# A change to a kernel

A Trainium2 kernel in Tile for eight cores. Each change is traced through the code before it is run; then its result is given, and at the end why.

## The inputs

From the reference program:

~~~python
kernel_name = 'mk_audio_tower_d2_tok_audfeat1024_r4_413e8f'
~~~

The reference program's inputs, by name, type and shape, before any split over the cores:

~~~text
x: bfloat16 [8, 128, 256]
L0_tok_W: bfloat16 [256, 128]
L0_tok_b: bfloat16 [256]
L0_attn_Wq: bfloat16 [256, 256]
L0_attn_Wk: bfloat16 [256, 256]
L0_attn_Wv: bfloat16 [256, 256]
L0_attn_Wo: bfloat16 [256, 256]
L0_attn_bo: bfloat16 [256]
L0_ffn_gate_w: bfloat16 [8, 256]
L0_ffn_gate_b: bfloat16 [8]
L0_ffn_w1: bfloat16 [8, 256, 1024]
L0_ffn_b1: bfloat16 [8, 1024]
L0_ffn_w2: bfloat16 [8, 1024, 256]
L0_ffn_b2: bfloat16 [8, 256]
L1_attn_ln_gamma: bfloat16 [256]
L1_attn_ln_beta: bfloat16 [256]
L1_attn_Wq: bfloat16 [256, 256]
L1_attn_bq: bfloat16 [256]
L1_attn_Wk: bfloat16 [256, 256]
L1_attn_bk: bfloat16 [256]
L1_attn_Wv: bfloat16 [256, 256]
L1_attn_bv: bfloat16 [256]
L1_attn_Wo: bfloat16 [256, 256]
L1_attn_bo: bfloat16 [256]
L1_attn_mu: bfloat16 [1, 1, 1, 1]
L1_ffn_weight: bfloat16 [256, 256]
L1_ffn_bias: bfloat16 [256]
~~~

## The kernel

This version passes the check below. Parts that the changes do not touch are left out, as marked.

~~~python
import contextlib
import itertools
import concourse.bass as bass
import concourse.tile as tile
from concourse import mybir
from concourse.kernels.custom_comms.operand import get_peer_info
from concourse.libnrt import ArmIdentity
F32 = mybir.dt.float32
BF = mybir.dt.bfloat16
F16 = mybir.dt.float16
I16 = mybir.dt.int16
I32 = mybir.dt.int32
ACT = mybir.ActivationFunctionType
ALU = mybir.AluOpType
AX = mybir.AxisListType
D = 256
T = 256
H = 16
E = 8
HID = 1024
LIMIT = 60.0
LN_EXP_SET = "natural_log_exp_and_others"
SIGMOID_SET = "sigmoid_and_others"
def input_shard_spec():
    return {"x": (("core_a", "core_b", "hbm"), None, None)}
def kernel(tc, ins, outs):
    nc = tc.nc
    groups = [list(range(8))]
    out = outs[0]
    with contextlib.ExitStack() as es:
        cp = es.enter_context(tc.sbuf_pool(name="const", bufs=1))
        wk = es.enter_context(tc.sbuf_pool(name="work", bufs=2))
        pa = es.enter_context(tc.psum_pool(name="pa", bufs=3))
        pn = es.enter_context(tc.psum_pool(name="pn", bufs=2))
        psc = es.enter_context(tc.psum_pool(name="psc", bufs=3))
        def PA(shape, dt=F32, name="pA"):
            return pa.tile(shape, dt, tag="A", name=name)
        def PN(shape, dt=F32, name="pN"):
            return pn.tile(shape, dt, tag="N", name=name)
        def PS(shape, dt=F32, name="pS"):
            return psc.tile(shape, dt, tag="S", name=name)
        kept = {}
        def ct(shape, dt, name):
            if name not in kept:
                kept[name] = cp.tile(shape, dt, name=name)
            return kept[name]
        x_sb = cp.tile([128, T], BF, name="x_sb")
        nc.sync.dma_start(out=x_sb[:], in_=ins["x"][0, :, :])
        tokw = cp.tile([128, 2, 128], BF, name="tokw")
        nc.scalar.dma_start(out=tokw[:], in_=ins["L0_tok_W"][:, :].rearrange("(c p) k -> p c k", p=128))
        raw = {}
        def load_w(nm, eng):
            t = cp.tile([128, 2, D], BF, name="raw_" + nm)
            eng.dma_start(out=t[:], in_=ins[nm][:, :].rearrange("(c p) k -> p c k", p=128))
            raw[nm] = t
        load_w("L0_attn_Wk", nc.sync)
        tokb = cp.tile([1, D], BF, name="tokb")
# ... lines 58 to 60 left out
        def load(shape, src, name):
            t = cp.tile(shape, BF, name=name)
            nc.sync.dma_start(out=t[:], in_=src)
            return t
        w1 = []
        w2 = []
        def load_expert(e):
            w1.append(load([128, 2, HID], ins["L0_ffn_w1"][e, :, :].rearrange("(c p) h -> p c h", p=128), f"w1_{e}"))
            w2.append(load([128, 8, D], ins["L0_ffn_w2"][e, :, :].rearrange("(c p) o -> p c o", p=128), f"w2_{e}"))
# ... lines 70 to 74 left out
        tb2 = cp.tile([2, D], BF, name="tb2")
# ... lines 76 to 87 left out
        vrows = cp.tile([10, 128], BF, name="vrows")
# ... lines 89 to 98 left out
        idb = cp.tile([128, 128], BF, name="idb")
# ... lines 100 to 102 left out
        idf = cp.tile([128, 128], F32, name="idf")
        nc.gpsimd.tensor_copy(idf[:], idb[:])
        dec = cp.tile([128, T], F32, name="dec")
        nc.vector.memset(dec[:], 0.9)
        eps1 = cp.tile([128, 1], F32, name="eps1")
        nc.vector.memset(eps1[:], 1e-5)
        eps2 = cp.tile([128, 1], F32, name="eps2")
        nc.vector.memset(eps2[:], 1e-11)
        eps400 = cp.tile([128, 1], F32, name="eps400")
        nc.vector.memset(eps400[:], 400.0 * 1e-5)
        ones1 = cp.tile([1, 128], BF, name="ones1")
        nc.vector.memset(ones1[:], 1.0)
        twenty2 = cp.tile([2, 128], BF, name="twenty2")
        nc.vector.memset(twenty2[:], 20.0)
        twenty = cp.tile([1, 128], BF, name="twenty")
        nc.vector.memset(twenty[:], 20.0)
        def zeros(shape, name, eng):
            t = cp.tile(shape, BF, name=name)
            n = 1
            for s in shape[1:]:
                n *= s
            eng.memset(t[:].bitcast(F32), 0.0)
            return t
        cmask = cp.tile([128, 128], BF, name="cmask")
        nc.gpsimd.memset(cmask[:], 1.0)
        nc.gpsimd.affine_select(out=cmask[:], in_=cmask[:], compare_op=ALU.is_ge, fill=0.0, base=0,
                                pattern=[[1, 128]], channel_multiplier=-1)
        par = cp.tile([128, 2], F32, name="par")
        nc.gpsimd.memset(par[:], 0.0)
        for j in range(4):
            nc.gpsimd.memset(par[32 * j:32 * j + 16, 0:1], 1.0)
        nc.gpsimd.tensor_scalar(par[:, 1:2], par[:, 0:1], -1.0, 1.0, ALU.mult, ALU.add)
        vext = [[cp.tile([128, H, 17], BF, name=f"vext{i}{t}") for t in range(2)] for i in range(2)]
        for i in range(2):
            for t in range(2):
                nc.gpsimd.memset(vext[i][t][:, :, 16:17], 1.0)
        hsel = cp.tile([128, 8], F32, name="hsel")
# ... lines 140 to 147 left out
        onesb = cp.tile([128, 128], BF, name="onesb")
        nc.gpsimd.memset(onesb[:], 1.0)
        hselb = cp.tile([128, 8], BF, name="hselb")
        nc.gpsimd.tensor_copy(hselb[:], hsel[:])
        ones8 = cp.tile([8, 1], F32, name="ones8")
        nc.gpsimd.memset(ones8[:], 1.0)
        mrow = cp.tile([128, 1], F32, name="mrow")
        nc.gpsimd.tensor_copy(mrow[:], idf[:, 16:17])
        for j in range(1, 4):
            nc.gpsimd.tensor_tensor(mrow[:], mrow[:], idf[:, 32 * j + 16:32 * j + 17], ALU.add)
        ones1f = cp.tile([1, 128], F32, name="ones1f")
        nc.gpsimd.memset(ones1f[:], 1.0)
        x10 = wk.tile([128, 2], F32, name="x10")
        nc.vector.tensor_scalar(x10[:, 0:1], x_sb[:, 0:1], 10.0, None, ALU.mult)
        nc.vector.tensor_scalar(x10[:, 1:2], x_sb[:, T - 1:T], 10.0, None, ALU.mult)
        zf = wk.tile([128, T], F32, name="zf", bufs=1)
        zb = wk.tile([128, T], F32, name="zb", bufs=1)
        z = [wk.tile([128, 128], BF, name=f"z{t}", bufs=1) for t in range(2)]
        nc.vector.tensor_tensor_scan(zb[:, ::-1], dec[:], x_sb[:, ::-1], x10[:, 1:2], ALU.mult, ALU.add)
        for t in range(2):
            a, b = 128 * t, 128 * (t + 1)
            with tc.issue_after(half.ins) if t else contextlib.nullcontext():
                nc.vector.tensor_tensor_scan(zf[:, a:b], dec[:, a:b], x_sb[:, a:b], zf[:, 127:128] if t else x10[:, 0:1],
                                             ALU.mult, ALU.add)
            half = nc.vector.tensor_tensor(z[t][:], zf[:, a:b], zb[:, a:b], ALU.add)
        tokwT = cp.tile([128, D], BF, name="tokwT")
        ps = PA([128, 2, 128], BF)
        for c in range(2):
            turned = nc.tensor.transpose(ps[:, c, :], tokw[:, c, :], idb[:])
        nc.scalar.copy(tokwT[:], ps[:].rearrange("p c k -> p (c k)"))
        def run(gen):
            for _ in gen:
                pass
        def chain(*gens):
            for g in gens:
                yield from g
        def wT(*a, **kw):
            run(wT2(*a, **kw))
        def wT2(nm, dst, eng, pad=False, scale=None, pool=PS):
            r = raw[nm]
            ps = pool([128, 2, D], BF, name="psw")
# ... lines 189 to 192 left out
            if pad:
                d, s = dst[:, :, :, 0:16], ps[:].rearrange("p k (h d) -> p k h d", d=16)
            else:
                d, s = dst[:], ps[:]
            if eng is nc.vector:
                nc.vector.tensor_scalar(d, s, 1.0 if scale is None else scale, None, ALU.mult)
# ... lines 199 to 202 left out
        last_evac = [None]
        def evac(eng, dst, src):
            if eng is nc.vector:
                last_evac[0] = nc.vector.tensor_copy(dst, src)
            else:
                last_evac[0] = nc.scalar.copy(dst, src)
        def norm(t, src, e_scale, e_bias, box, dt=BF, after=(), after_ln=(), after_xn=()):
            st = wk.tile([128, 6], F32, name=f"st{t}")
            mv = wk.tile([128, 2], F32, name=f"mv{t}")
            with contextlib.ExitStack() as order:
                for i in after:
                    order.enter_context(tc.issue_after(i.ins))
                nc.vector.bn_stats(out=st[:], in_=src)
            box["aggr"] = marks["aggr"] = nc.vector.bn_aggr(out=mv[:], in_=st[:])
            rs = wk.tile([128, 1], F32, name=f"rs{t}")
            rl = wk.tile([128, 1], F32, name=f"rl{t}")
            with contextlib.ExitStack() as order:
                for i in after_ln:
                    order.enter_context(tc.issue_after(i.ins))
                nc.scalar.activation(rl[:], mv[:, 1:2], ACT.Ln, bias=e_bias, scale=e_scale)
            box["rs"] = marks["rs"] = nc.scalar.activation(rs[:], rl[:], ACT.Exp, scale=-0.5)
            yield
            xn = wk.tile([128, D], dt, name=f"xn{t}_{dt}")
            with contextlib.ExitStack() as order:
                for get in after_xn:
                    order.enter_context(tc.issue_after(get().ins))
                marks["xn"] = nc.vector.tensor_scalar(xn[:], src, mv[:, 0:1], rs[:], ALU.subtract, ALU.mult)
            box["xn"] = xn
            yield
        def flip(xn, dst, eng):
            ps = PS([128, 2, 128], BF, name="psx")
            for c in range(2):
                marks["flip"] = nc.tensor.transpose(ps[:, c, :], xn[:, c * 128:(c + 1) * 128], idb[:])
            evac(eng, dst[:], ps[:])
            return last_evac[0]
        def values(li, t, xT, wv, eng):
            pv = (PN if (li, t) == (1, 0) else PA)([128, D], name="pv")
            for k in range(2):
                nc.tensor.matmul(pv[:], lhsT=xT[:, k, :], rhs=wv[:, k, :], start=(k == 0), stop=(k == 1))
            dst, src = vext[li][t][:, :, 0:16], pv[:].rearrange("p (h d) -> p h d", d=16)
            if li == 0:
                nc.scalar.mul(dst, src, 20.0)
            else:
                evac(eng, dst, src)
        def project(li, t, xT, wq, wk_, wv, bq, bk):
            q = ct([128, 2, 128], BF, f"q{li}{t}")
# ... lines 249 to 267 left out
            if bq is None:
                nc.scalar.copy(q[:], pq[:])
                for pr in range(2):
                    marks["k"] = nc.vector.tensor_scalar(k2[pr][:], pk[:], par[:, pr:pr + 1], None, ALU.mult)
            else:
                for c in range(2):
                    nc.scalar.activation(q[:, c, :], pq[:, c, :], ACT.Identity, bias=bq[:, c:c + 1])
                for c in range(2):
                    for pr in range(2):
                        nc.vector.tensor_scalar(k2[pr][:, c, :], pk[:, c, :], bk[:, c:c + 1], par[:, pr:pr + 1], ALU.add, ALU.mult)
            yield
            if (li, t) == (1, 0):
                values(li, t, xT, wv, nc.vector)
                yield
        def score_pair(q, k2, jp, both=None):
            s = [next(both)([128, 4, 128], name="sc") for b in range(2)] if both else \
                [PS([128, 4, 128], name=f"s{b}") for b in range(2)]
            for c in range(2):
                for pr in range(2):
                    for b in range(2):
                        r = 32 * (2 * jp + b)
                        marks["sc"] = nc.tensor.matmul(s[b][:, 2 * c + pr, :], lhsT=k2[pr][r:r + 32, c, :], rhs=q[r:r + 32, c, :],
                                         start=True, stop=True)
            return s, [[2 * (4 * (i // 2) + 2 * jp + b) + i % 2 for i in range(4)] for b in range(2)]
        def score_pair_padded(q, k, jp):
            s = [PS([128, 4, 128], name=f"s{b}") for b in range(2)]
            for g in range(4):
                for b in range(2):
                    r = 32 * (2 * jp + b)
                    nc.tensor.matmul(s[b][:, g, :], lhsT=k[r:r + 32, g, :], rhs=q[r:r + 32, g, :], start=True, stop=True)
            return s, [[4 * g + 2 * jp + b for g in range(4)] for b in range(2)]
        marks = {}
        def after(name):
            return tc.issue_after(marks[name].ins) if name else contextlib.nullcontext()
        class Attend:
            def __init__(self, li, t, num=None):
                self.li, self.t = li, t
                self.num = PN([128, H, 17], name=f"num{t}") if num is None else num
                self.first = True
            def add(self, heads, kt, p):
                for i, hh in enumerate(heads):
                    self.last = nc.tensor.matmul(self.num[:, hh, :], lhsT=p[:, i, :], rhs=vext[self.li][kt][:, hh, :],
                                                 start=self.first, stop=True, skip_group_check=True)
                    self.first = False
        def block0(att, pair, kt, late=nc.gpsimd, hold=0, behind=False):
            done = []
            for jp in range(2):
                with contextlib.ExitStack() as order:
                    if behind:
                        order.enter_context(tc.issue_after(marks["mm"].ins))
                    s, heads = pair(kt, att.t, jp)
                for b in range(2):
# ... lines 320 to 328 left out
            for i, (heads, p) in enumerate(done):
                with after("mm" if att.t else None):
                    att.add(heads, kt, p)
                if hold:
                    yield
        def residual(h, bo, name):
            po = PA([128, D], name=name)
            for i in range(2):
                nc.tensor.matmul(po[:], lhsT=idb[:], rhs=h[i][:], start=i == 0, stop=False)
            marks["res"] = nc.tensor.matmul(po[:], lhsT=ones1[:], rhs=bo[:], start=False, stop=False)
            return po
        def halves(h, name):
            hl = [wk.tile([128, D], BF, name=f"{name}{i}", bufs=1) for i in range(2)]
            nc.gpsimd.tensor_copy(hl[0][:], h[:])
            nc.gpsimd.tensor_tensor(hl[1][:], h[:], hl[0][:], ALU.subtract)
            return hl
        def residual0():
            po = PN([128, D], name="po0")
            nc.tensor.matmul(po[:], lhsT=twenty2[:], rhs=tb2[:], start=True, stop=False)
            nc.tensor.matmul(po[:], lhsT=z[0][:], rhs=tokwT[:], start=False, stop=False)
            return po
        def attn_output(t, h, att, wo, bo, hn, eng, pool=PN, into=None):
            rr = wk.tile([128, H, 1], F32, name=f"rr{t}")
            aN = wk.tile([128, H, 16], BF, name=f"aN{t}")
            aT = wk.tile([128, 2, 128], BF, name=f"aT{t}")
            nc.vector.reciprocal(rr[:], att.num[:, :, 16:17])
            marks["aN"] = nc.vector.tensor_tensor(aN[:], att.num[:, :, 0:16], rr[:].to_broadcast([128, H, 16]), ALU.mult)
            yield
            po = pool([128, D], name=f"po{t}") if into is None else into[0]
            pt = PS([128, 2, 128], BF, name="paT")
            for c in range(2):
                marks["T"] = nc.tensor.transpose(pt[:, c, :], aN[:].rearrange("p h d -> p (h d)")[:, c * 128:(c + 1) * 128], idb[:])
            with after("stat" if (att.li, t) == (1, 1) else None):
                evac(eng, aT[:], pt[:])
            if into is None:
                with after("mm" if (att.li, t) == (0, 1) else None):
                    nc.tensor.matmul(po[:], lhsT=(ones1 if att.li else twenty)[:], rhs=bo[:], start=True, stop=False)
            yield
            for c in range(2):
                marks["wo"] = nc.tensor.matmul(po[:], lhsT=aT[:, c, :], rhs=wo[:, c, :], start=False, stop=(c == 1))
            if into is None:
                if att.li:
                    nc.vector.tensor_tensor(hn[:], po[:], h[:], ALU.add)
                else:
                    nc.vector.scalar_tensor_tensor(hn[:], po[:], 0.05, h[:], ALU.mult, ALU.add)
            yield
        wq0 = cp.tile([128, 2, D], BF, name="wq0")
        wk0 = cp.tile([128, 2, D], BF, name="wk0")
        wv0 = cp.tile([128, 2, D], BF, name="wv0")
        wo0 = cp.tile([128, 2, D], BF, name="wo0")
        gwT = cp.tile([128, 2, E], BF, name="gwT")
        b1T = cp.tile([128, 64], F32, name="b1T")
        h0 = [cp.tile([128, D], F32, name=f"h0_{t}") for t in range(2)]
        xT0 = [cp.tile([128, 2, 128], BF, name=f"xT0_{t}") for t in range(2)]
        def enter0(t, box, after=(), after_ln=(), after_xn=()):
            yield from norm(t, ph[t][:], 1.0, eps400[:], box, after=after, after_ln=after_ln, after_xn=after_xn)
            box["flip"] = flip(box["xn"], xT0[t], nc.vector)
            yield
            yield from project(0, t, xT0[t], wq0, wk0, wv0, None, None)
        def rest0(t):
            values(0, t, xT0[t], wv0, nc.scalar)
            yield
        def prep_l0():
            ps = PA([128, 2, E], BF)
            for c in range(2):
                nc.tensor.transpose(ps[:, c, :], gw[:, c * 128:(c + 1) * 128], idb[0:8, 0:8])
            nc.vector.tensor_copy(gwT[:], ps[:])
            yield
            ps = PA([128, 64], BF)
            nc.tensor.transpose(ps[:], b1r[:], idb[0:64, 0:64])
            nc.vector.tensor_copy(b1T[:], ps[:])
            yield
        def safe_pairs():
            wqp = cp.tile([128, 2, H, 32], BF, name="wqp")
            wkp = cp.tile([128, 2, H, 32], BF, name="wkp")
# ... lines 404 to 408 left out
            qs = [cp.tile([128, 4, 128], BF, name=f"qS{t}") for t in range(2)]
            ks = [cp.tile([128, 4, 128], BF, name=f"kS{t}") for t in range(2)]
            qm = [cp.tile([128, 4, 128], BF, name=f"qM{t}") for t in range(2)]
            for t in range(2):
                for w, d in ((wqf, qs[t]), (wkf, ks[t])):
# ... lines 414 to 420 left out
                    else:
                        nc.vector.tensor_scalar(d[:], ps[:], mrow[:], None, ALU.add)
            for t in range(2):
                m = wk.tile([128, 2, 4, 4], F32, name="m")
                for kt in range(t + 1):
                    for jp in range(2):
                        s = [PS([128, 4, 128], name=f"s{b}") for b in range(2)]
                        for b in range(2):
# ... lines 429 to 431 left out
                            for g in range(4):
                                nc.tensor.matmul(s[b][:, g, :], lhsT=qs[t][r:r + 32, g, :], rhs=ks[kt][r:r + 32, g, :],
                                                 start=kt != t, stop=True, skip_group_check=True)
                            nc.vector.tensor_reduce(m[:, kt, :, 2 * jp + b], s[b][:], AX.X, ALU.max)
                if t == 1:
                    nc.vector.tensor_tensor(m[:, 0, :, :], m[:, 0, :, :], m[:, 1, :, :], ALU.max)
                msel = cp.tile([128, 4, 4, 32], BF, name=f"msel{t}")
                nc.vector.memset(msel[:], 0.0)
# ... lines 440 to 447 left out
                nc.scalar.copy(qm[t][:], ps[:])
            return lambda kt, t, jp: score_pair_padded(qm[t], ks[kt], jp)
        flag = cp.tile([1, 1], I32, name="flag")
        sqs = []
        def squares():
            for t in range(2):
                for i, nm in ((0, f"q0{t}"), (1, f"k0{t}0"), (1, f"k0{t}1")):
                    sq = wk.tile([128, 2, 128], BF, name="sq", bufs=6)
                    nc.gpsimd.tensor_tensor(sq[:], kept[nm][:], kept[nm][:], ALU.mult)
                    sqs.append((t, i, sq))
            yield
        def bound():
            nrm = wk.tile([8, 2, 2], F32, name="nrm", bufs=1)
            tops = []
            for i in range(2):
                pn_ = (PS if i == 0 else PA)([8, 2, 2, 128], name="pn")
                first = True
                for t in range(2):
                    for sq in [q for u, j, q in sqs if (u, j) == (t, i)]:
                        for c in range(2):
                            marks["pn"] = nc.tensor.matmul(pn_[:, c, t, :], lhsT=hselb[:], rhs=sq[:, c, :], start=first,
                                                           stop=True, skip_group_check=True)
                            first = False
                tops.append(pn_)
            for i in range(2):
                nc.vector.tensor_reduce(nrm[:, i, :], tops[i][:].rearrange("h c t n -> h c (t n)"), AX.X, ALU.max)
                yield
            over = wk.tile([8, 2], F32, name="over", bufs=1)
# ... lines 476 to 484 left out
        xTm = [cp.tile([128, 2, 128], BF, name=f"xTm{t}") for t in range(2)]
        gate = [cp.tile([128, E], F32, name=f"gate{t}") for t in range(2)]
        acc = [cp.tile([128, D], F32, name=f"acc{t}") for t in range(2)]
        h1 = [cp.tile([128, D], F32, name=f"h1_{t}") for t in range(2)]
        def gating(t):
            box = {}
            if t == 0:
                yield from norm(t, po0[0][:], 1.0, eps400[:], box)
            else:
                yield from norm(t, h1[t][:], 1.0, eps1[:], box)
            flip(box["xn"], xTm[t], nc.vector)
            if t == 0:
                with after("xn"):
                    nc.scalar.mul(h1[0][:], po0[0][:], 0.05)
            yield
        def gates(t):
# ... lines 501 to 504 left out
            lg = wk.tile([128, E], F32, name=f"lg{t}")
            top = wk.tile([128, 8], F32, name=f"top{t}")
            nm = wk.tile([128, 1], F32, name=f"nm{t}")
            ssum = wk.tile([128, 1], F32, name=f"ssum{t}")
            nc.vector.tensor_tensor(lg[:], pl[:], gb[:], ALU.add)
            nc.vector.max(out=top[:], in_=lg[:])
            nc.vector.tensor_scalar(nm[:], top[:, 0:1], -1.0, None, ALU.mult)
            nc.scalar.activation(gate[t][:], lg[:], ACT.Exp, bias=nm[:], accum_out=ssum[:])
            yield
            nc.vector.reciprocal(ssum[:], ssum[:])
            nc.vector.tensor_scalar(lg[:], lg[:], top[:, 1:2], ssum[:], ALU.is_ge, ALU.mult)
            nc.vector.tensor_tensor(gate[t][:], gate[t][:], lg[:], ALU.mult)
            yield
            if t:
                yield
                yield
            gTp = PS([8, 128], name="gTp")
            nc.tensor.transpose(gTp[:], gate[t][:], idf[:])
            gT = wk.tile([8, 128], BF, name=f"gT{t}")
            nc.vector.tensor_copy(gT[:], gTp[:])
            yield
            pb2 = PS([128, D], name="pb2")
            nc.tensor.matmul(pb2[:], lhsT=gT[:], rhs=b2[:], start=True, stop=True)
            nc.vector.tensor_tensor(acc[t][:], pb2[:], h1[t][:], ALU.add)
            yield
        def experts(items, ahead, bg, quiet=0, pace=1):
            def step():
                if i0 >= quiet:
                    for _ in range(pace):
                        next(bg, None)
            def second(e, t, hT):
                py = PA([128, D], name="py")
                for c in range(8):
                    marks["py"] = nc.tensor.matmul(py[:], lhsT=hT[c // 4][:, c % 4, :], rhs=w2[e][:, c, :], start=(c == 0), stop=(c == 7))
                marks["acc"] = nc.vector.scalar_tensor_tensor(acc[t][:], py[:], gate[t][:, e:e + 1], acc[t][:], ALU.mult, ALU.add)
            prev = None
            for i0, (e, t) in enumerate(items):
                hT = [wk.tile([128, 4, 128], BF, name=f"hT{i}") for i in range(2)]
                for i in range(2):
                    phid = PA([128, 4, 128], name="phid")
                    for c4 in range(4):
                        c = 4 * i + c4
                        for k in range(2):
                            marks["mm"] = nc.tensor.matmul(phid[:, c4, :], lhsT=w1[e][:, k, c * 128:(c + 1) * 128], rhs=xTm[t][:, k, :],
                                             start=(k == 0), stop=(k == 1))
                    o = e * 8 + 4 * i
                    if i == 0:
                        for c4 in range(4):
                            nc.scalar.activation(hT[i][:, c4, :], phid[:, c4, :], ACT.Relu, bias=b1T[:, o + c4:o + c4 + 1])
                    else:
                        nc.vector.tensor_tensor(hT[i][:], phid[:], b1T[:, o:o + 4].unsqueeze(2).to_broadcast([128, 4, 128]),
                                                ALU.add)
                        nc.vector.tensor_scalar(hT[i][:], hT[i][:], 0.0, None, ALU.max)
                    step()
                if prev is None:
                    run(ahead)
                else:
                    second(*prev)
                    step()
                prev = (e, t, hT)
            second(*prev)
        wq1 = cp.tile([128, 2, D], BF, name="wq1")
        wk1 = cp.tile([128, 2, D], BF, name="wk1")
        wv1 = cp.tile([128, 2, D], BF, name="wv1")
        wo1 = cp.tile([128, 2, D], BF, name="wo1")
        wf1 = cp.tile([128, 2, D], BF, name="wf1")
        def prep0():
            for nm, w in (("L1_attn_Wo", wo1), ("L1_ffn_weight", wf1)):
                wT(nm, w, nc.scalar)
                yield
        def quant(dst, src, sc, shp, name, scaled=None):
            a = wk.tile(shp, F16, name="qa" + name, bufs=1)
            m = wk.tile(shp, F16, name="qm" + name, bufs=1)
            if scaled is None:
                nc.vector.tensor_scalar(a[:], src, sc, 448.0, ALU.mult, ALU.min)
            else:
                nc.vector.tensor_scalar(a[:], scaled, 448.0, -448.0, ALU.min, ALU.max)
            yield
            nc.vector.tensor_scalar(m[:].bitcast(I16), a[:].bitcast(I16), 0x7C00, None, ALU.bitwise_and)
            yield
            nc.vector.tensor_scalar(m[:], m[:], 2.0 ** -6, 192.0, ALU.max, ALU.mult)
            yield
            if scaled is None:
                nc.vector.scalar_tensor_tensor(a[:], a[:], -448.0, m[:], ALU.max, ALU.add)
            else:
                nc.vector.tensor_tensor(a[:], a[:], m[:], ALU.add)
            yield
            nc.vector.tensor_tensor(dst, a[:], m[:], ALU.subtract)
            yield
        prep = {}
        def prep1():
            vcp = PS([128, 10], BF)
            nc.tensor.transpose(vcp[:], vrows[:], idb[0:10, 0:10])
            vc = cp.tile([128, 10], F32, name="vc")
            nc.vector.tensor_copy(vc[:], vcp[:])
            yield
            yield
            betab = cp.tile([128, 2], BF, name="betab")
            nc.vector.tensor_copy(betab[:], vc[:, 2:4])
            nmuf = cp.tile([128, 1], F32, name="nmuf")
            nc.vector.tensor_scalar(nmuf[:], nmu[:], -1.0, None, ALU.mult)
            prep["nmuf"] = nmuf
            yield
            yield
            pc = PS([128, 3, 2], name="pc")
            for i, w in enumerate((wq1, wk1, wv1)):
                for c in range(2):
                    for k in range(2):
                        nc.tensor.matmul(pc[:, i, c:c + 1], lhsT=w[:, k, c * 128:(c + 1) * 128], rhs=betab[:, k:k + 1],
                                         start=(k == 0), stop=(k == 1))
            bcol = cp.tile([128, 3, 2], F32, name="bcol")
            nc.vector.tensor_tensor(bcol[:], pc[:], vc[:, 4:10].rearrange("p (i c) -> p i c", c=2), ALU.add)
            nc.vector.tensor_scalar(bcol[:, 0, :], bcol[:, 0, :], 0.25, None, ALU.mult)
            prep["bcol"] = bcol
            bk1 = cp.tile([128, 2], F32, name="bk1")
            nc.vector.tensor_scalar(bk1[:], bcol[:, 1, :], par[:, 1:2], None, ALU.mult)
            prep["bk1"] = bk1
            yield
            vbb = cp.tile([128, 2], BF, name="vbb")
            nc.vector.tensor_copy(vbb[:], bcol[:, 2, :])
            yield
            yield
            pr = PS([1, D], name="pr")
            for c in range(2):
                nc.tensor.matmul(pr[:], lhsT=vbb[:, c:c + 1], rhs=wo1[:, c, :], start=(c == 0), stop=(c == 1))
            bo1b = cp.tile([1, D], BF, name="bo1b")
            nc.vector.tensor_tensor(bo1b[:], pr[:], bo1[:], ALU.add)
            prep["bo1"] = bo1b
            yield
            for k in range(2):
                nc.gpsimd.tensor_scalar(wq1[:, k, :], wq1[:, k, :], vc[:, k:k + 1], 0.25, ALU.mult, ALU.mult)
                nc.gpsimd.tensor_scalar(wk1[:, k, :], wk1[:, k, :], vc[:, k:k + 1], 1.0, ALU.mult, ALU.mult)
                nc.gpsimd.tensor_scalar(wv1[:, k, :], wv1[:, k, :], vc[:, k:k + 1], 1.0, ALU.mult, ALU.mult)
            yield
        def prep2():
            bdg = cp.tile([128, 4, 128], BF, name="bdg")
            for i in range(4):
                nc.gpsimd.tensor_scalar(bdg[:, i, :], idb[:], prep["bcol"][:, i // 2, i % 2:i % 2 + 1], None, ALU.mult)
            prep["bdg"] = bdg
            wf = raw["L1_ffn_weight"]
            am = wk.tile([128, 1], F32, name="am")
            with after("acc"):
                nc.vector.tensor_reduce(am[:], wf[:], AX.XY, ALU.max, apply_absolute_value=True)
            yield
            yield
            pt = PS([128, 128], name="pt")
            nc.tensor.matmul(pt[:], lhsT=am[:].to_broadcast([128, 128]), rhs=idf[:], start=True, stop=True)
            wscb = cp.tile([128, 2], F32, name="wscb")
            nc.vector.tensor_reduce(wscb[:, 0:1], pt[:], AX.X, ALU.max)
            nc.vector.tensor_scalar(wscb[:, 0:1], wscb[:, 0:1], 1e-12, None, ALU.max)
            nc.vector.reciprocal(wscb[:, 0:1], wscb[:, 0:1])
            yield
            nc.vector.tensor_scalar(wscb[:, 0:1], wscb[:, 0:1], 448.0, 448.0, ALU.mult, ALU.min)
            nc.vector.reciprocal(wscb[:, 1:2], wscb[:, 0:1])
            prep["wscb"] = wscb
            yield
            wfT = cp.tile([128, 2, D], BF, name="wfT")
            yield from quant(wfT[:], wf1[:], wscb[:, 0:1], [128, 2, D], "w")
            prep["wfT"] = wfT
            yield
        def enter1(t):
            box = {}
            yield from norm(t, acc[t][:], 1.0 + 1e-6, eps2[:], box)
            xT = ct([128, 2, 128], BF, f"xT1_{t}")
            if t:
                proj = project(1, t, xT, wq1, wk1, wv1, None, None)
                next(proj)
            flip(box["xn"], xT, nc.vector)
            yield
            if t:
# ... lines 675 to 680 left out
        def block1(kt, t, sg=None, eng=None):
# ... lines 682 to 685 left out
            def scores(jp):
                got, heads = score_pair(kept[f"q1{t}"], [kept[f"k1{kt}{i}"] for i in range(2)], jp, both=exp_rings if keep else None)
                for b in range(2):
                    u = 2 * jp + b
                    s[u] = got[b]
                    units[(kt, t, jp, b)] = (heads[b], p[:, u, :, :])
            def expo(u):
                marks["exp"] = nc.scalar.activation(p[:, u, :, :], s[u][:], ACT.Exp)
                if sg is not None:
                    eng.tensor_tensor(p[:, u, :, :], p[:, u, :, :], sg[:, u, :, :], ALU.mult)
            def copy(u):
                if keep and (kt, t, u // 2) != (1, 1, 1):
                    sc = ct([128, 2 if kt * t else 4, 4, 128], F16, f"sc{kt}{t}")
                    nc.vector.tensor_scalar(sc[:, u, :, :], s[u][:], prep["nmuf"][:], None, ALU.add)
            if (kt, t) == (0, 1):
                for jp in range(2):
# ... lines 702 to 704 left out
                yield
                return
            for jp in range(2):
                scores(jp)
# ... lines 709 to 712 left out
        def sigmoid1(kt, t, jps=(0, 1), mul=True, early=False):
            for jp in jps:
# ... lines 715 to 717 left out
                for b in range(2):
                    if mul:
                        sg = wk.tile([128, 4, 128], BF, name="sg")[:]
# ... lines 721 to 723 left out
                    if mul:
                        p = units[(kt, t, jp, b)][1]
                        marks["mul"] = nc.vector.tensor_tensor(p, p, sg, ALU.mult)
                    yield
        def sigmoids(kt, t, a, eng):
            p, sc = kept[f"P{kt}{t}_1"][:, a:a + 2, :, :], kept[f"sc{kt}{t}"][:, a:a + 2, :, :]
            sg = sc.bitcast(BF)
            nc.scalar.activation(sg, sc, ACT.Sigmoid)
            marks["mul"] = eng.tensor_tensor(p, p, sg, ALU.mult)
        wT("L0_attn_Wk", wk0, nc.scalar)
        ph = [PN([128, D], name=f"ph{t}") for t in range(2)]
# ... lines 735 to 740 left out
        next(ent)
        ent1 = enter0(1, boxes[1], [boxes[0]["aggr"]], [boxes[0]["rs"]], [lambda: marks["k"]])
        next(ent1)
        with tc.issue_after(boxes[0]["rs"].ins):
            wT("L0_attn_Wq", wq0, nc.scalar, scale=0.25)
        next(ent)
        with after("xn"):
            wT("L0_attn_Wv", wv0, nc.vector)
        next(ent)
        with tc.issue_after(last_evac[0].ins):
            wT("L0_attn_Wo", wo0, nc.vector)
        run(ent)
        po0 = [None]
        def trunk(safe):
# ... lines 755 to 762 left out
            if not safe:
                run(rest0(0))
                with after("sc"):
                    run(prep_l0())
                nc.vector.tensor_scalar(h0[1][:], ph[1][:], 0.05, None, ALU.mult)
            next(first)
            ao = attn_output(0, None, att[0], wo0, None, None, nc.vector, into=po0)
            run(first)
            next(ao)
            if not safe:
                next(ent1)
                next(ent1)
                with after("flip"):
                    po0[0] = residual0()
                with tc.issue_after(att[0].last.ins):
# ... lines 778 to 781 left out
            if not safe:
                with tc.issue_after(last_evac[0].ins):
                    run(ent1)
                with after("T"):
                    wT("L1_attn_Wq", wq1, nc.scalar, pool=PN)
            run(ao)
            if not safe:
                with after("wo"):
                    run(rest0(1))
            att[1] = Attend(0, 1)
            fill = block0(att[1], pair, 0)
            gt = gating(0)
            next(gt)
            with after("wo"), after("rs"):
                next(fill)
            if not safe:
                turn = wT2("L1_attn_Wk", wk1, nc.vector, pool=PA)
                with after("wo"), after("aggr"):
                    next(turn)
            next(gt)
            if not safe:
                with after("xn"):
                    run(turn)
            run(gt)
            if not safe:
                with after("wo"), tc.issue_after(last_evac[0].ins):
                    wT("L1_attn_Wv", wv1, nc.vector, pool=PA)
            def back0():
                yield from fill
                yield from block0(att[1], pair, 1, nc.vector if safe else nc.gpsimd, 2, True)
                yield from attn_output(1, h0[1], att[1], wo0, bo0, h1[1], nc.vector)
                yield from gating(1)
                yield from gates(1)
                if not safe:
                    yield from squares()
                    yield from prep0()
                    yield from prep1()
            def back1():
                for _ in enter1(0):
                    yield
                    yield
                other = iter(()) if safe else prep2()
                for _ in sigmoid1(0, 0, mul=False):
                    next(other, None)
                    yield
                    next(other, None)
                yield from other
                with tc.issue_after(units["last"].ins):
                    nc.scalar.preload_act_table_set(LN_EXP_SET)
# ... lines 831 to 834 left out
            experts([(e, 0) for e in range(E)], ahead, bg, 1, 1)
            run(bg)
            bg = back1()
            experts([(e, 1) for e in range(E)], (), bg, 0, 1)
            run(bg)
            own = block1(0, 0, kept["sg00"], nc.vector if safe else nc.gpsimd)
            with after("py"):
                next(own)
            ent = enter1(1)
            next(ent)
            other = iter(()) if safe else bound()
            with after("aggr"), after("py"):
                next(other, None)
            with after("rs"), after("py" if safe else "pn"):
                run(own)
            next(ent)
            next(ent)
            with tc.issue_after(last_evac[0].ins):
                next(other, None)
            run(ent)
            next(other, None)
            run(block1(0, 1))
            rest = block1(1, 0)
            next(rest)
            with after("sc"):
                run(other)
            run(rest)
            run(block1(1, 1))
            with after("exp"):
                nc.scalar.preload_act_table_set(SIGMOID_SET)
        att1 = [None, None]
        def add1(kt, t):
            if att1[t] is None:
                att1[t] = Attend(1, t)
            for jp in range(2):
                for b in range(2):
                    heads, p = units[(kt, t, jp, b)]
                    att1[t].add(heads, kt, p)
        trunk(False)
        unsafe = nc.values_load(flag[:], engines=[mybir.EngineType.PE, mybir.EngineType.Activation, mybir.EngineType.DVE],
# ... lines 875 to 877 left out
        h3s = [cp.tile([128, D], F32, name="h3_0"), None]
        tails = []
        xs = [cp.tile([128, D], F32, name=f"xs{t}") for t in range(2)]
        ams = [None, None]
        def leave1(t):
            h3 = h3s[t]
            yield from attn_output(t, acc[t], att1[t], wo1, prep["bo1"], h3, nc.vector, into=[h3] if t else None)
            st = wk.tile([128, 6], F32, name=f"st{t}")
            mv = wk.tile([128, 2], F32, name=f"mv{t}")
            rs = wk.tile([128, 1], F32, name=f"rs{t}")
            rl = wk.tile([128, 1], F32, name=f"rl{t}")
            ctr = wk.tile([128, D], F32, name=f"ctr{t}", bufs=1)
            am = wk.tile([128, 1], F32, name=f"am{t}", bufs=1)
            with after("aN"), after("top" if t else None):
                nc.vector.bn_stats(out=st[:], in_=h3[:])
            marks["stat"] = nc.vector.bn_aggr(out=mv[:], in_=st[:])
            nc.vector.tensor_scalar(ctr[:], h3[:], mv[:, 0:1], None, ALU.subtract)
            marks["top"] = nc.vector.tensor_reduce(am[:], ctr[:], AX.X, ALU.max, apply_absolute_value=True)
            yield "stats"
            with tc.issue_after(units["last"].ins):
                nc.scalar.activation(rl[:], mv[:, 1:2], ACT.Ln, bias=eps1[:])
            nc.scalar.activation(rs[:], rl[:], ACT.Exp, scale=-0.5)
            nc.vector.tensor_scalar(am[:], am[:], rs[:], 1.0 if t == 0 else ams[0][:], ALU.mult, ALU.max)
            ams[t] = am
            nc.gpsimd.tensor_scalar(xs[t][:], ctr[:], rs[:], 448.0, ALU.mult, ALU.mult)
            tails.append((ctr, mv))
        hl = halves(acc[1], "hl")
        late = sigmoid1(1, 1, (1,), early=True)
        next(late)
        sigmoids(1, 0, 0, nc.vector)
        sigmoids(1, 0, 2, nc.vector)
        with after("mul"):
            values(1, 1, kept["xT1_1"], wv1, nc.vector)
        add1(0, 0)
        add1(1, 0)
        sigmoids(0, 1, 0, nc.gpsimd)
        sigmoids(0, 1, 2, nc.vector)
        lv0 = leave1(0)
        next(lv0)
        with tc.issue_after(att1[0].last.ins):
            h3s[1] = residual(hl, prep["bo1"], "h3_1")
        with after("res"):
            next(lv0)
        sigmoids(1, 1, 0, nc.vector)
        run(late)
        with after("mul"):
            next(lv0)
        with tc.issue_after(marks["wo"].ins):
            add1(0, 1)
        add1(1, 1)
        with tc.issue_after(units["last"].ins):
            nc.scalar.preload_act_table_set(LN_EXP_SET)
        lv1 = leave1(1)
        next(lv1)
        run(lv0)
        run(lv1)
        pam = PS([128, 128], name="pam")
        with tc.issue_after(marks["wo"].ins):
            marks["pam"] = nc.tensor.transpose(pam[:], ams[1][:].to_broadcast([128, 128]), idf[:])
        a2 = cp.tile([128, 1], F32, name="a2")
        marks["a2"] = nc.vector.tensor_reduce(a2[:], pam[:], AX.X, ALU.max)
        every = cp.tile([128, 8], F32, name="every")
        with tc.collective(replica_groups=groups, shared_outs=[every[:]], sems=1) as cc:
            (recv,) = cc.sems
            inc = cc.remote_dma_broadcast_einops(every[:], a2[:], remote_sem=recv, repeat="R p f -> S p (R f)")
            cc.wait_inc(recv, inc, acquire=[every[:]])
        rb = [cp.tile([128, D], F32, name=f"rb{t}") for t in range(2)]
        for t in range(2):
            ctr, mv = tails[t]
            nc.gpsimd.tensor_scalar(rb[t][:], ctr[:], mv[:, 0:1], None, ALU.add)
            nc.gpsimd.tensor_tensor(rb[t][:], rb[t][:], ffb[:], ALU.add)
        xT4 = [wk.tile([128, 2, 128], F32, name=f"xT4_{t}", bufs=1) for t in range(2)]
        for t in range(2):
            ps = PS([128, 2, 128], F32, name="psx")
            with tc.issue_after(marks["pam"].ins):
              for c in range(2):
                nc.tensor.transpose(ps[:, c, :], xs[t][:, c * 128:(c + 1) * 128], idf[:])
            if t == 0:
                with tc.issue_after(marks["a2"].ins):
                    nc.vector.tensor_copy(xT4[t][:], ps[:])
            else:
                nc.scalar.copy(xT4[t][:], ps[:])
        sx = cp.tile([128, 3], F32, name="sx")
        nc.vector.tensor_reduce(sx[:, 0:1], every[:], AX.X, ALU.max)
        nc.vector.reciprocal(sx[:, 1:2], sx[:, 0:1])
        wscb, wfT = prep["wscb"], prep["wfT"]
        nc.gpsimd.tensor_scalar(sx[:, 2:3], sx[:, 0:1], 1.0 / 448.0, wscb[:, 1:2], ALU.mult, ALU.mult)
        pieces = [(0, 0, 64), (0, 64, 128), (1, 0, 128)]
        xq = [wk.tile([128, 2, b - a], BF, name=f"xq{i}", bufs=1) for i, (t, a, b) in enumerate(pieces)]
        xc = [wk.tile([128, 2, b - a], F16, name=f"xc{i}", bufs=1) for i, (t, a, b) in enumerate(pieces)]
        run(quant(xq[0][:], xT4[0][:, :, 0:64], sx[:, 1:2], [128, 2, 64], "x0"))
        for i, (t, a, b) in list(enumerate(pieces))[1:]:
            nc.scalar.mul(xc[i][:], xT4[t][:, :, a:b], sx[:, 1:2])
            run(quant(xq[i][:], None, None, [128, 2, b - a], f"x{i}", scaled=xc[i][:]))
        xq[2:] = [xq[2][:, :, 0:64], xq[2][:, :, 64:128]]
        pieces[2:] = [(1, 0, 64), (1, 64, 128)]
        mine = [cp.tile([128, D], BF, name=f"mine{i}") for i in range(len(pieces))]
        allo = [w1[i][:].rearrange("p c h -> p (c h)").rearrange("p (r d) -> p r d", d=D) for i in range(len(pieces))]
        for i, (t, a, b) in enumerate(pieces):
            pf = PA([128, D], name="pf")
            for k in range(2):
                nc.tensor.matmul(pf[a:b, :], lhsT=xq[i][:, k, :], rhs=wfT[:, k, :], start=(k == 0), stop=(k == 1))
            nc.vector.scalar_tensor_tensor(mine[i][a:b, :], pf[a:b, :], sx[a:b, 2:3], rb[t][a:b, :], ALU.mult, ALU.add)
        n = len(pieces)
        with tc.collective(replica_groups=groups, shared_outs=allo, sems=2 * n) as cc:
            core = {a.logical: a for a in (ArmIdentity(k, n=128) for k in range(128))}
            for arm in tc.SwitchCoreId([mybir.EngineType.Pool], n=128):
                rank = arm.logical % 8
                first = arm.logical - rank
                peer = get_peer_info(arm.pa, core[first].pa)
                for i, (t, a, b) in enumerate(pieces):
                    cc.remote_dma(allo[i][a:b, rank, :], mine[i][a:b, :], remote_sem=cc.sems[i], pid=peer.peer_pid,
                                  routing_id=peer.peer_routing_id, dma_engine_mask=peer.peer_dma_mask,
                                  local_sem=cc.sems[n + i])
                    cc.wait_inc(cc.sems[n + i], peer.peer_dma_mask.bit_count(), acquire=[allo[i]],
                                acquire_for_writing=[mine[i][:]], block_collective=i == n - 1)
                if rank == 0:
                    for i in range(n):
                        inc = sum(get_peer_info(core[first + r].pa, arm.pa).peer_dma_mask.bit_count()
                                  for r in range(8))
                        cc.wait_inc(cc.sems[i], inc, acquire=[allo[i]])
        with tc.If(pid == 0):
            for i, (t, a, b) in enumerate(pieces):
                nc.sync.dma_start(out=out[:, t * 128 + a:t * 128 + b, :].rearrange("b p d -> p b d"), in_=allo[i][a:b])
~~~

## The check

Each version is built for the chip and then run in the instruction-level simulator with its race detector on. The run must end, and the outputs must be finite and agree with the reference within bounds. A version can fail by a data race, a semaphore race, a deadlock, NaN or inf, wrong values, a read of memory that it has not written, or a refusal by the build. The simulator fills memory that was never written with NaN and refuses most reads of bytes that still belong to an earlier tile. Tile gives a tile its slot at its first write; tiles of one tag take their slots in the order in which the code first writes them, while other ready work may be reordered; a deadlock over slots is found when the kernel is built.

## Change 1, to the kernel above

~~~diff
--- before.py
+++ after.py
@@ -591,6 +591,13 @@
             yield
             nc.vector.tensor_tensor(dst, a[:], m[:], ALU.subtract)
             yield
+        def quant_short(dst, src, sc, shp, name):
+            a, m, c, r = [wk.tile(shp, F16, name=f"q{i}{name}", bufs=1) for i in range(4)]
+            nc.vector.tensor_scalar(a[:], src, sc, 448.0, ALU.mult, ALU.min)
+            nc.vector.tensor_scalar(m[:].bitcast(I16), a[:].bitcast(I16), 0x7C00, 0x2400, ALU.bitwise_and, ALU.max)
+            nc.vector.tensor_scalar(c[:], a[:], -448.0, None, ALU.max)
+            nc.vector.scalar_tensor_tensor(r[:], m[:], 192.0, c[:], ALU.mult, ALU.add)
+            return nc.vector.scalar_tensor_tensor(dst, m[:], -192.0, r[:], ALU.mult, ALU.add)
         prep = {}
         def prep1():
             vcp = PS([128, 10], BF)
@@ -965,10 +972,11 @@
         pieces = [(0, 0, 64), (0, 64, 128), (1, 0, 128)]
         xq = [wk.tile([128, 2, b - a], BF, name=f"xq{i}", bufs=1) for i, (t, a, b) in enumerate(pieces)]
         xc = [wk.tile([128, 2, b - a], F16, name=f"xc{i}", bufs=1) for i, (t, a, b) in enumerate(pieces)]
-        run(quant(xq[0][:], xT4[0][:, :, 0:64], sx[:, 1:2], [128, 2, 64], "x0"))
+        marks["x0"] = quant_short(xq[0][:], xT4[0][:, :, 0:64], sx[:, 1:2], [128, 2, 64], "x0")
         for i, (t, a, b) in list(enumerate(pieces))[1:]:
             nc.scalar.mul(xc[i][:], xT4[t][:, :, a:b], sx[:, 1:2])
-            run(quant(xq[i][:], None, None, [128, 2, b - a], f"x{i}", scaled=xc[i][:]))
+            with after("x0" if i == 2 else None):
+                run(quant(xq[i][:], None, None, [128, 2, b - a], f"x{i}", scaled=xc[i][:]))
         xq[2:] = [xq[2][:, :, 0:64], xq[2][:, :, 64:128]]
         pieces[2:] = [(1, 0, 64), (1, 64, 128)]
         mine = [cp.tile([128, D], BF, name=f"mine{i}") for i in range(len(pieces))]
~~~

### Trace

1. Hunk 1 adds `quant_short`: four `wk` tiles with bufs=1, names `q0x0` to `q3x0`, F16 [128, 2, 64], and five Vector instructions, the last returned. Hunk 2 replaces the generator call for piece 0 with `quant_short`, keeps its result in `marks["x0"]`, and wraps the quantisation of piece i == 2 in `after("x0")`. No PSUM bank, DMA or explicit semaphore changes.

2. Names and space. The tags `q0x0`..`q3x0` differ from `qax1`, `qmx1`, `qax2`, `qmx2`, `qaw`, `qmw`. The tiles q00 and similar live in `cp` through `ct`. Each tile holds 2*64*2 = 256 bytes per partition; four replace two, so growth is 512 bytes. Each tag is allocated once, so no slot is awaited. The comprehension's `i` is local, and `a, m, c, r` are local to the function, leaving the outer `ctr, mv, a, b` alone.

3. Writers before readers. `a` is written from `xT4[0][:, :, 0:64]`, which the copy under `marks["a2"]` filled, and from `sx[:, 1:2]`, written by the reciprocal. `m` reads `a`; `c` reads `a`; `r` reads `m` and `c`; `dst` reads `m` and `r`. Every tile is fully written at [128, 2, 64] before its read. Same-engine read-after-write on Vector needs a semaphore according to the Trainium skill's VectorE page. These are all pool tiles with tracked accesses, through the bitcast too, so the framework inserts the waits. Nothing is written in place, so `m` and `c` may run in either order.

4. Values. F16 0x2400 has exponent field 9, so it is 2^(9-15) = 2^-6, the constant of `quant`. For a = 1.3: bits and 0x7C00 give 0x3C00, max with 0x2400 leaves 0x3C00 = 1.0. r = 192 + 1.3 = 193.3; the F16 spacing in [128, 256) is 0.125, so r = 193.25 and dst = 1.25, a three-mantissa-bit result. For a = 0: the mask gives 0, the max gives 0x2400, r = 192/64 = 3 and dst = 0. For a = -448: the mask gives 2^8, c = -448, r = 49152 - 448 = 48704; F16 spacing there is 32 and 48704/32 = 1522, exact, so dst = -448. The sign bit is removed by the mask, so the signed int16 order equals the order of magnitudes.

5. Rounding against `quant`. The old code stored 192*m in F16 exactly (1.5 times a power of two) and added with one rounding to F16. The new `scalar_tensor_tensor` computes m*192 + c in fp32 and rounds once on storing `r`. The last instruction subtracts 192*m in fp32, exact. Largest magnitude is 49152 + 448 = 49600, below 65504. The result is the same.

6. Does `ALU.bitwise_and, ALU.max` in one `tensor_scalar` compute that maximum? The first operation is bitwise, the second arithmetic. The Trainium skill's page on scalar operands and raw-bit mode says the converters pass raw bits, immediates are raw patterns, and fp32 arithmetic on small raw patterns acts like integer arithmetic below 2^24 for add. Positive fp32 patterns, subnormals among them, also order as their integers do. So 0x2400 against 0x3C00 as raw patterns gives 0x3C00, and against 0 gives 0x2400. Read numerically as int16 with 9216.0, the maximum is the same. The bad combination would be raw data against the immediate encoded as fp32 9216.0. The Trainium skill does not say whether a mixed pair is refused or how its second immediate is encoded. This stays open; no printed line shows a failure.

7. Operand legality. All inputs and outputs are in SBUF, start at partition 0 and are two-byte aligned. Both tensor inputs of each `scalar_tensor_tensor` share quadrant 0, so the cross-quadrant hang condition is absent.

8. Can the new edge close a cycle? `after("x0")` is entered only for i == 2, after `marks["x0"]` exists. The piece 2 Vector instructions queue behind x0's last. That one needs only `xT4[0]` and `sx`, neither of which waits for piece 2. `xc[2]` is made by Scalar outside the block, and nothing there waits on the edge. For i == 1, `after(None)` is a null context. No cycle.

9. Downstream, `xq[0]` is complete before the matmul of piece 0 reads it, by the tracked write. Collective counts and pieces are untouched.

10. Weighing: data flow, space, order and arithmetic close. The riskiest new access is the mixed `bitwise_and`/`max` instruction on `m`; raw-bit and integer readings both give the right exponent, supported by step 6, while a refusal remains possible. The forecast is a pass.

Verdict before the run: it passes the check (chance of passing: 64 in 100).

### Result

The version was refused by the build.

~~~text
AssertionError: tensor_scalar: op0=bitwise_and and op1=max pair a bitwise op with an arithmetic op; both must be bitwise or both arithmetic (bypass pairs with either)
~~~

## Why change 1 failed

Another version passed the same check. Against the failing version:

~~~diff
--- before.py
+++ after.py
@@ -589,15 +589,8 @@
             else:
                 nc.vector.tensor_tensor(a[:], a[:], m[:], ALU.add)
             yield
-            nc.vector.tensor_tensor(dst, a[:], m[:], ALU.subtract)
-            yield
-        def quant_short(dst, src, sc, shp, name):
-            a, m, c, r = [wk.tile(shp, F16, name=f"q{i}{name}", bufs=1) for i in range(4)]
-            nc.vector.tensor_scalar(a[:], src, sc, 448.0, ALU.mult, ALU.min)
-            nc.vector.tensor_scalar(m[:].bitcast(I16), a[:].bitcast(I16), 0x7C00, 0x2400, ALU.bitwise_and, ALU.max)
-            nc.vector.tensor_scalar(c[:], a[:], -448.0, None, ALU.max)
-            nc.vector.scalar_tensor_tensor(r[:], m[:], 192.0, c[:], ALU.mult, ALU.add)
-            return nc.vector.scalar_tensor_tensor(dst, m[:], -192.0, r[:], ALU.mult, ALU.add)
+            marks["q" + name] = nc.vector.tensor_tensor(dst, a[:], m[:], ALU.subtract)
+            yield
         prep = {}
         def prep1():
             vcp = PS([128, 10], BF)
@@ -972,10 +965,10 @@
         pieces = [(0, 0, 64), (0, 64, 128), (1, 0, 128)]
         xq = [wk.tile([128, 2, b - a], BF, name=f"xq{i}", bufs=1) for i, (t, a, b) in enumerate(pieces)]
         xc = [wk.tile([128, 2, b - a], F16, name=f"xc{i}", bufs=1) for i, (t, a, b) in enumerate(pieces)]
-        marks["x0"] = quant_short(xq[0][:], xT4[0][:, :, 0:64], sx[:, 1:2], [128, 2, 64], "x0")
+        run(quant(xq[0][:], xT4[0][:, :, 0:64], sx[:, 1:2], [128, 2, 64], "x0"))
         for i, (t, a, b) in list(enumerate(pieces))[1:]:
             nc.scalar.mul(xc[i][:], xT4[t][:, :, a:b], sx[:, 1:2])
-            with after("x0" if i == 2 else None):
+            with after("qx0" if i == 2 else None):
                 run(quant(xq[i][:], None, None, [128, 2, b - a], f"x{i}", scaled=xc[i][:]))
         xq[2:] = [xq[2][:, :, 0:64], xq[2][:, :, 64:128]]
         pieces[2:] = [(1, 0, 64), (1, 64, 128)]
~~~

The line at fault is `nc.vector.tensor_scalar(m[:].bitcast(I16), a[:].bitcast(I16), 0x7C00, 0x2400, ALU.bitwise_and, ALU.max)` in `quant_short`. It puts a bitwise first operation and an arithmetic second operation into one `tensor_scalar`. The deciding rule comes from the message: both operations must be bitwise or both arithmetic, and bypass pairs with either. `bitwise_and` with `max` is neither, so the builder's assertion stops the build when the call `marks["x0"] = quant_short(...)` traces that instruction.

The kernel's own `quant` keeps the two kinds apart. It masks with `0x7C00, None, ALU.bitwise_and` on the int16 view, then uses a separate `nc.vector.tensor_scalar(m[:], m[:], 2.0 ** -6, 192.0, ALU.max, ALU.mult)`, where both operations are arithmetic and the operand is F16. The first hunk of the repair deletes `quant_short`, and the second calls `quant` for piece 0 again. That removes the illegal pair altogether, so it is a cure and not a silenced check. The edge for piece 2 survives under the new mark `"qx0"`, set inside `quant`. The other instructions of `quant_short` were never judged by the full check: not run.

On a chip. The build refuses this version, so no program exists and nothing reaches a chip.

The trace in hindsight. Step 6 found the right instruction and the right question, "Does `ALU.bitwise_and, ALU.max` in one `tensor_scalar` compute that maximum?", but spent itself on the value that the maximum would have. Whether the pair is allowed was left open, and step 10 still forecast a pass, treating a possible refusal as the lesser case.

The page on scalar operands and raw-bit mode describes bit-vector mode as a mode of the stream converters: raw bits pass and scalars are not converted, while arithmetic operands are converted to fp32. One instruction asking for both conventions was a strong warning, and `quant` splits exactly there. The page does not state the refusal itself.

Step 7, "Operand legality", checked memory, alignment and quadrants but not the pairing of operations. Step 4's sums hold: 0x2400 is 2^-6 in F16, and 48704 is 1522 times 32. So do step 2's 512 bytes of growth. These show what the short form would compute if it were legal.

To carry over. When an edit fuses two operations into one `tensor_scalar`, check that both are bitwise or both are arithmetic before working out the value; a mask on an integer view followed by `max` needs two instructions.
